# A change to a kernel

A Trainium2 kernel in raw Bass. Each change is traced through the code before it is run; then its result is given, and at the end why.

## The inputs

From the reference program:

~~~python
kernel_name = 'mk_seq_postln_d1_jaxref_r4_a4bc7a'
~~~

The reference program's inputs, by name, type and shape:

~~~text
L0_attn_x: float32 [8, 2048, 256]
L0_attn_W_in: float32 [256, 1024]
L0_attn_conv_w: float32 [512, 1, 4]
L0_attn_conv_b: float32 [512]
L0_attn_W_xproj: float32 [512, 33]
L0_attn_A_log: float32 [512, 16]
L0_attn_D: float32 [512]
L0_attn_W_out: float32 [512, 256]
L0_ffn_w_gate: float32 [704, 256]
L0_ffn_w_up: float32 [704, 256]
L0_ffn_w_down: float32 [256, 704]
~~~

## The kernel

This version passes the check below. Parts that the changes do not touch are left out, as marked.

~~~python
from contextlib import ExitStack
import concourse.bass as bass
from concourse import mybir
ALU = mybir.AluOpType
ACT = mybir.ActivationFunctionType
AX_X = mybir.AxisListType.X
F32 = mybir.dt.float32
F32R = mybir.dt.float32r
BF16 = mybir.dt.bfloat16
P = 128
TPS = 4
ST = TPS * P
EPS = 1e-5
QB = 16
TWO22 = 4194304.0
TIE = 1.0 - 2.0 ** -24
HALF_STEP = 1.5 * TWO22
def at_least(eng, sem, value):
    if isinstance(value, int) and value <= 0:
        return
    eng.wait_ge(sem, value)
def capped(value, top):
    return min(value, top) if isinstance(value, int) else value
def block_kernel(nc, x, x_t, W_in, conv_w, conv_b, W_xproj, D_skip, W_out, w_gate, w_up, w_down, out):
    B, L, DM = x.shape
    DI = W_in.shape[1] // 2
    NS = (W_xproj.shape[1] - 1) // 2
    NX = W_xproj.shape[1]
    KC = conv_w.shape[2]
    FF = w_gate.shape[0]
    KM = DM // P
    NB = DI // P
    SPS = L // ST
    NSUP = B * SPS
    NT = NSUP * TPS
    FC = FF // P
    FR = FF - FC * P
    H3 = 3 * NS
    QX = DM // QB
    QH = FF // QB
# ... lines 41 to 44 left out
    with ExitStack() as ctx:
        def sb(name, shape, dt=F32):
            return ctx.enter_context(nc.sbuf_tensor(name, shape, dt))
        def sem(name):
            return ctx.enter_context(nc.semaphore(name))
# ... lines 50 to 59 left out
        dsk = sb("dsk", [P, NB])
# ... lines 61 to 63 left out
        szr = sb("szr", [P, NB, SPS, ST])
        xcr = sb("xcr", [P, NB, SPS, ST])
        ctr = sb("ctr", [H3, SPS, ST], F32R)
        r1 = sb("r1", [P, TPS, DM])
        xin = sb("xin", [P, KM, ST])
        xt_hi = sb("xt_hi", [P, KM, ST], F32R)
        xt_lo = sb("xt_lo", [P, KM, ST], F32R)
# ... lines 71 to 82 left out
        hcat = sb("hcat", [H3, DI], F32R)
# ... lines 84 to 104 left out
        pgu = ctx.enter_context(nc.psum_tensor("pgu", [P, 3 * 512], F32))
        pa = ctx.enter_context(nc.psum_tensor("pa", [P, 512], F32))
        pb = ctx.enter_context(nc.psum_tensor("pb", [P, 512], F32))
        pc = ctx.enter_context(nc.psum_tensor("pc", [P, 512], F32))
        pd = ctx.enter_context(nc.psum_tensor("pd", [P, 512], F32))
        pe_ = ctx.enter_context(nc.psum_tensor("pe_", [P, 512], F32))
# ... lines 111 to 123 left out
        xin_landed = sem("xin_landed")
        xt_h = sem("xt_h")
        xt_l = sem("xt_l")
# ... lines 127 to 133 left out
        xc_saved = [sem("xc_saved0"), sem("xc_saved1")]
# ... lines 135 to 137 left out
        ssm_added = sem("ssm_added")
        z_pe = sem("z_pe")
        z_ready = sem("z_ready")
# ... lines 141 to 148 left out
        h_ready = sem("h_ready")
        ct_pe = sem("ct_pe")
        ct_ready = sem("ct_ready")
        y_pe = sem("y_pe")
        yd_done = sem("yd_done")
        g_ready = sem("g_ready")
        xres_landed = [sem("xres_landed0"), sem("xres_landed1")]
        o_pe = sem("o_pe")
# ... lines 157 to 187 left out
        NWEIGHTS = 7
        flat_sz = szr[:, :, :, :].rearrange("p a b c -> p (a b c)")
        flat_xc = xcr[:, :, :, :].rearrange("p a b c -> p (a b c)")
        GW = (FC + 1) * DM
# ... lines 192 to 198 left out
        GQ = GW // QB
# ... lines 200 to 206 left out
        W_DONE = {(half, n): count for half, n, count in W_STEPS}
        def blocks(ap):
            return ap.rearrange("p (n k) -> p n k", k=QB)
        def spread(ap):
            return ap.unsqueeze(2).broadcast_to([P, ap.shape[1], QB])
        def walk(body, fori, last=1):
            for s in range(2):
                body(-SPS, s, -1, s)
            with fori(2, SPS) as s:
                body(-SPS, s, -1, s)
            for s in range(SPS):
                body(s, s + SPS, 0, s)
            with fori(1, B - last) as b:
                for s in range(SPS):
                    body(b * SPS + s, b * SPS + s + SPS, b, s)
            for b in range(B - last, B):
                for s in range(SPS):
                    body(b * SPS + s, b * SPS + s + SPS, b, s)
            for s in range(2):
                body(NSUP + s, NSUP + SPS + s, B, s)
        def wait_apart(eng, *waits):
            waits = [(sm, v if isinstance(v, int) else eng.to_reg(v)) for sm, v in waits
                     if not (isinstance(v, int) and v <= 0)]
            eng.wait_ge(id_ready, 2)
            for sm, v in waits:
                eng.wait_ge(sm, v)
        def exists(number, top=NT):
            return not isinstance(number, int) or 0 <= number < top
        def ring_place(s, j):
            if j > 0:
                return j - 1, s
            return NB - 1, ((s + SPS - 1) % SPS if isinstance(s, int) else s - 1)
        def late_y(j, s):
            return j == 0 and isinstance(s, int) and s == 0
        def tail_here(j, s, sg):
            return exists(sg - 1, NSUP) and j == (0 if late_y(0, s) else 1)
        block = ctx.enter_context(nc.Block())
        @block.sync
        def _(q):
            for raw, w in ((raw_g, w_gate), (raw_u, w_up)):
                v = raw.rearrange("p (c k) -> p c k", c=FC + 1)
                q.dma_start(v[:, 0:FC, :], w[0:FC * P, :].rearrange("(c p) k -> p c k", p=P))\
                    .then_inc(gu_landed, 16)
                q.dma_start(v[0:FR, FC, :], w[FC * P:FF, :]).then_inc(gu_landed, 16)
            q.dma_start(raw_in.rearrange("p (k n) -> p k n", k=KM),
                        W_in.rearrange("(k p) n -> p k n", p=P)).then_inc(w_landed, 16)
            q.dma_start(raw_d.rearrange("p (m k) -> p m k", m=KM),
                        w_down.rearrange("(m p) k -> p m k", p=P)).then_inc(w_landed, 16)
            q.dma_start(wout[:, :, :], W_out.rearrange("(c p) n -> p c n", p=P)).then_inc(w_landed, 16)
            q.dma_start(wxp[:, :, :], W_xproj.rearrange("(c p) n -> p c n", p=P)).then_inc(w_landed, 16)
            q.dma_start(cw[:, :, :], conv_w.rearrange("(c p) a k -> p c (a k)", p=P)).then_inc(w_landed, 16)
            with nc.allow_non_contiguous_dma(reason="512 values, once"):
                q.dma_start(cb[:, :], conv_b.rearrange("(c p) -> p c", p=P)).then_inc(w_landed, 16)
                q.dma_start(dsk[:, :], D_skip.rearrange("(c p) -> p c", p=P)).then_inc(w_landed, 16)
            q.dma_start(xin[:, :, :], xcols[0]).then_inc(xin_landed, 16)
            def body(i, sg, b, s):
                for j in range(TPS):
                    u, w = 4 * sg + j, 4 * i + j
                    v, to, tz = u - 1, w - 4, w - 8
                    if exists(to + 1):
                        at_least(q, r_done, to)
                        q.dma_start(xres[:, (j + 1) % 2, :], xtile[to + 1])\
                            .then_inc(xres_landed[(j + 1) % 2], 16)
                    if j == 1 and exists(sg, NSUP) and not (isinstance(sg, int) and sg == NSUP - 1):
                        q.wait_ge(xt_h, 2 * sg + 2)
                        q.wait_ge(xt_l, 2 * sg + 2)
                        q.dma_start(xin[:, :, :], xcols[sg + 1]).then_inc(xin_landed, 16)
                    if exists(v):
                        jb, sb_ = ring_place(s, j)
                        wait_apart(q, (xc_ready, v + 1), (yd_done, w))
                        q.dma_start(xcr[:, jb, sb_, :], xcs[:, jb % 2, :]).then_inc(xc_saved[jb % 2], 16)
                    if exists(tz):
                        q.wait_ge(out_ready, tz + 1)
                        q.dma_start(of[tz], outb[:, j % 2, :]).then_inc(out_saved[j % 2], 16)
            walk(body, q.Fori, last=2)
            for k in range(2):
                q.wait_ge(out_saved[k], 16 * (NT // 2))
        @block.gpsimd
        def _(pool):
# ... lines 286 to 294 left out
            for n, width in enumerate(W_WIDTH):
                pool.wait_ge(wq_link, W_DONE[2, n])
                pool.tensor_tensor(blocks(quant_w[n][:, 0:width]), blocks(w_big[n][:, 0:width]),
                                   spread(w_small[n][1][:, 0:width // QB]), ALU.mult).then_inc(wq_ready, 1)
            def gate(i, j, s, w):
                pool.wait_ge(yd_done, w + 1)
                pool.wait_ge(z_ready, w + 1)
                pool.tensor_tensor(g[:, s % 2, j, :], g[:, s % 2, j, :], szr[:, j, s, :], ALU.mult)\
                    .then_inc(g_ready, 1)
            def body(i, sg, b, s):
                for j in range(TPS):
                    u, w = 4 * sg + j, 4 * i + j
                    v, to, tx, tg, td, tz = u - 1, w - 4, w - 5, w - 6, w - 7, w - 8
                    p1, p2 = exists(sg, NSUP), exists(i, NSUP)
                    if p2 and not late_y(j, s):
                        gate(i, j, s, w)
                    if p1:
                        wait_apart(pool, (conv, 2 * u))
                        if isinstance(s, int) and s == 0:
                            pool.memset(xps[:, 0:KC - 1], 0.0).then_inc(hist_set, 1)
                        else:
                            pool.tensor_copy(xps[:, 0:KC - 1], hist[:, j, :]).then_inc(hist_set, 1)
                    if exists(tx):
                        pool.wait_ge(xq_link, 6 * tx + 6)
                        at_least(pool, xq_pe, tx)
                        pool.tensor_tensor(blocks(xv[:, :]), blocks(xnq[:, :]), spread(qsx[:, 1, :]),
                                           ALU.mult).then_inc(xprod_done, 1)
                    if j == 0 and exists(v):
                        st = sg - 1
                        wait_apart(pool, (ssm_added, 4 * st + 4), (ct_pe, st))
                        c_in = ssm[:, :, 1 + NS:NX]
                        c2 = ccat[:, :, :].rearrange("p t (a n) -> p t a n", a=3)
                        pool.tensor_copy(c2[:, :, 0, :].bitcast(F32R), c_in)
                        pool.tensor_copy(c2[:, :, 2, :].bitcast(F32R), c_in).then_inc(cc_hi, 1)
                        pool.wait_ge(cc_hi, st + 1)
                        pool.tensor_tensor(c2[:, :, 1, :].bitcast(F32R), c_in, c2[:, :, 0, :], ALU.subtract)\
                            .then_inc(cc_ready, 1)
                    if exists(to):
                        wait_apart(pool, (mv1_done, to + 1), (r1_ready, to))
                        pool.tensor_scalar(rs1[:, :], mv1[:, 1:2], EPS, None, ALU.add).then_inc(rs1_eps, 1)
                        pool.wait_ge(rs1_eps, to + 1)
                        pool.tensor_tensor(rs1[:, :], rs1[:, :], nhalf[:, :], ALU.pow).then_inc(rs1_done, 1)
                        wait_apart(pool, (rs1_done, to + 1))
                        pool.tensor_scalar(nm1[:, :], mv1[:, 0:1], rs1[:, :], -1.0, ALU.mult, ALU.mult)\
                            .then_inc(nm1_done, 1)
                    if p1:
                        wait_apart(pool, (hist_set, u + 1), (xp_copied, u + 1))
                        pool.tensor_copy(hist[:, j, :], xps[:, ST:ST + KC - 1])
                        wait_apart(pool, (first_tap, u + 1))
                        pool.tensor_tensor(acc[:, :], acc[:, :], tap0[:, :], ALU.add).then_inc(tap_done, 1)
                    if exists(tg):
                        pool.wait_ge(hq_link, 6 * tg + 6)
                        pool.tensor_tensor(blocks(hbuf[:, FF:2 * FF]), blocks(hnq[:, :]),
                                           spread(qsh[:, 1, :]), ALU.mult).then_inc(hprod_done, 1)
                    if exists(td):
                        wait_apart(pool, (mv2_done, td + 1), (out_ready, td))
                        pool.tensor_scalar(rs2[:, :], mv2[:, 1:2], EPS, None, ALU.add).then_inc(rs2_eps, 1)
                        pool.wait_ge(rs2_eps, td + 1)
                        pool.tensor_tensor(rs2[:, :], rs2[:, :], nhalf[:, :], ALU.pow).then_inc(rs2_done, 1)
                        wait_apart(pool, (rs2_done, td + 1))
                        pool.tensor_scalar(nm2[:, :], mv2[:, 0:1], rs2[:, :], -1.0, ALU.mult, ALU.mult)\
                            .then_inc(nm2_done, 1)
                    if p2 and late_y(j, s):
                        gate(i, j, s, w)
            walk(body, pool.Fori)
        def weight_groups():
            groups = []
            for n, base in ((0, 0), (1, FF)):
                for k in range(KM):
                    rows = [(c, P if c < FC else FR) for c in range(FC + 1)]
                    for part in (rows[0:4], rows[4:]):
                        pieces = [(quant_w[n][0:m, c * DM + k * P:c * DM + (k + 1) * P], m)
                                  for c, m in part]
                        width = sum(m for _, m in part)
                        lo = base + part[0][0] * P
                        groups.append((P, pieces, wgu_hi[:, k, lo:lo + width], wgu_lo[:, k, lo:lo + width]))
            for c in range(FC + 1):
                m = P if c < FC else FR
                pieces = [(quant_w[2][:, h * FF + c * P:h * FF + c * P + m], P) for h in range(KM)]
                groups.append((m, pieces, wd_hi[0:m, c, :], wd_lo[0:m, c, :]))
            return groups
        W_GROUPS = weight_groups()
        W_NEEDS = [1] * 4 + [2] * 4 + [3] * (FC + 1)
        @block.tensor
        def _(pe):
# ... lines 380 to 392 left out
            def split_product(bank, n, pairs):
                for m, (lhsT, rhs) in enumerate(pairs):
                    mm = pe.matmul(bank, lhsT, rhs, start=(m == 0), stop=(m == len(pairs) - 1))
                return mm
            def y_product(j, s, b, i, w, ssm_before):
                wait_apart(pe, (h_ready, b + 1), (ct_ready, i + 1), (yd_done, w), (ssm_added, ssm_before))
                pe.matmul(pc[:, :], hcat[:, j * P:(j + 1) * P], ctr[:, s, :], start=True, stop=True)\
                    .then_inc(y_pe, 1)
            def projection(bank, cols):
                return split_product(bank, ST, [(win_hi[:, k, cols], xt_hi[:, k, :]) for k in range(KM)]
                                     + [(win_hi[:, k, cols], xt_lo[:, k, :]) for k in range(KM)]
                                     + [(win_lo[:, k, cols], xt_hi[:, k, :]) for k in range(KM)])
            def z_product(j, s, u, sg):
                at_least(pe, z_ready, u)
                if j == 0:
                    pe.wait_ge(xt_l, 2 * sg + 2)
                projection(pb[:, :], slice(DI + j * P, DI + (j + 1) * P)).then_inc(z_pe, 1)
            def partial_state(sg, y_before):
                pe.wait_ge(dB_ready, sg)
                pe.wait_ge(xct_copied, 4 * sg)
                pe.wait_ge(ssm_added, 4 * sg)
                at_least(pe, yd_done, y_before)
                for t in range(TPS):
                    mm = pe.matmul(pc[0:H3, :], dB[:, t, :], xct[:, t, :],
                                   start=(t == 0), stop=(t == TPS - 1))
                mm.then_inc(h_pe, 1)
            def transposed_c(sg, xp_before, xct_before):
                wait_apart(pe, (cc_ready, sg), (xp_copied, xp_before), (xct_copied, xct_before))
                for t in range(TPS):
                    mm = pe.transpose(pa[0:H3, t * P:(t + 1) * P], ccat[:, t, :], ident[:, :])
                mm.then_inc(ct_pe, 1)
            def output_projection(i, j, s, to, td):
                pe.wait_ge(g_ready, 4 * i)
                at_least(pe, hqT_hi, 2 * td + 2)
                at_least(pe, hqT_lo, 2 * td + 2)
                at_least(pe, r_done, to)
                for c in range(NB):
                    mm = pe.matmul(pd[:, 0:DM], g[:, (s + 1) % 2, c, j * P:(j + 1) * P],
                                   wout[:, c, :], start=(c == 0), stop=(c == NB - 1))
                mm.then_inc(o_pe, 1)
            def transposed_x(td, tx):
                pe.wait_ge(xprod_done, tx + 1)
                at_least(pe, hqT_hi, 2 * td + 1)
                at_least(pe, hqT_lo, 2 * td + 1)
                at_least(pe, xqT_lo, tx)
                for c in range(KM):
                    mm = pe.transpose(pe_[:, c * P:(c + 1) * P], xv[:, c * P:(c + 1) * P], ident[:, :])
                mm.then_inc(xq_pe, 1)
            def transposed_conv(j, jb, sg, u, v, p1):
                pe.wait_ge(xc_ready, v + 1)
                if p1:
                    pe.wait_ge(xp_copied, u + 1)
                if j == 1:
                    at_least(pe, ct_ready, sg)
                for t in range(TPS):
                    mm = pe.transpose(pa[:, t * P:(t + 1) * P], xcs[:, jb % 2, t * P:(t + 1) * P],
                                      ident[:, :])
                mm.then_inc(xct_pe, 1)
            def state_projection(j, jb, s, sg, v, w):
                pe.wait_ge(xc_ready, v + 1)
                at_least(pe, yd_done, w if late_y(j, s) else w + 1)
                at_least(pe, ssm_added, v)
                if j == 1:
                    at_least(pe, h_added, sg)
                for t in range(TPS):
                    mm = pe.matmul(pc[:, t * NX:(t + 1) * NX], xcs[:, jb % 2, t * P:(t + 1) * P],
                                   wxp[:, jb, :], start=True, stop=True)
                mm.then_inc(ssm_pe, 1)
# ... lines 461 to 471 left out
            def gate_and_up(tg):
                pe.wait_ge(xqT_hi, tg + 1)
                pe.wait_ge(xqT_lo, tg + 1)
                at_least(pe, h_done, tg)
                for lo in range(0, 2 * FF, 512):
                    hi_ = min(lo + 512, 2 * FF)
                    pairs = [(xqT[:, k, :], wgu_hi[:, k, lo:hi_]) for k in range(KM)] \
                        + [(xqT[:, k, :], wgu_lo[:, k, lo:hi_]) for k in range(KM)] \
                        + [(xqT[:, KM + k, :], wgu_hi[:, k, lo:hi_]) for k in range(KM)]
                    mm = split_product(pgu[:, lo:hi_], hi_ - lo, pairs)
                mm.then_inc(gu_pe, 1)
            def body(i, sg, b, s):
                for j in range(TPS):
                    u, w = 4 * sg + j, 4 * i + j
                    v, to, tx, tg, td, tz = u - 1, w - 4, w - 5, w - 6, w - 7, w - 8
                    p1, p2 = exists(sg, NSUP), exists(i, NSUP)
                    jb = (j - 1) % NB
                    after_late = j == 1 and late_y(0, s)
                    if p2 and not late_y(j, s) and not after_late:
                        y_product(j, s, b, i, w, capped(v, NT))
                    if exists(tg) and not after_late:
                        gate_and_up(tg)
                    if exists(td):
                        pe.wait_ge(hprod_done, td + 1)
# ... lines 496 to 504 left out
                            mm = pe.transpose(pd[:, (n - 4) * P:(n - 3) * P],
                                              hbuf[:, FF + n * P:FF + (n + 1) * P], ident[:, :])
                        mm.then_inc(hq_pe, 1)
                    if p2 and after_late:
                        y_product(j, s, b, i, w, capped(v, NT))
                    if p1:
                        if j == 0:
                            pe.wait_ge(xt_l, 2 * sg + 2)
                        at_least(pe, xct_copied, v)
                        at_least(pe, xp_copied, u)
                        if j == 1 and late_y(0, s):
                            at_least(pe, ct_ready, sg)
                        projection(pa[:, :], slice(j * P, (j + 1) * P)).then_inc(xp_pe, 1)
                    if not late_y(j, s) and p1:
                        z_product(j, s, u, sg)
                    if j != 1 and exists(v):
                        state_projection(j, jb, s, sg, v, w)
                    if exists(to):
                        output_projection(i, j, s, to, td)
                    if exists(tx):
                        transposed_x(td, tx)
                    if j == 1 and tail_here(j, s, sg):
                        partial_state(sg, w + 1)
                        transposed_c(sg, u + 1, v)
                    if j != 1 and exists(v):
                        transposed_conv(j, jb, sg, u, v, p1)
                    if exists(td):
                        down_projection(to, td)
                    if j == 1 and exists(v):
                        state_projection(j, jb, s, sg, v, w)
                        transposed_conv(j, jb, sg, u, v, p1)
                    if late_y(j, s) and p1:
                        z_product(j, s, u, sg)
                    if j == 0 and tail_here(j, s, sg):
                        partial_state(sg, w)
                        transposed_c(sg, u + 1 if p1 else u, u)
                    if late_y(j, s) and exists(tg + 1):
                        gate_and_up(tg + 1)
                    if p2 and late_y(j, s):
                        y_product(j, s, b, i, w, u)
            walk(body, pe.Fori)
        @block.scalar
        def _(act):
            act.wait_ge(w_landed, 16 * NWEIGHTS)
            act.activation(win_hi[:, :, :].rearrange("p k n -> p (k n)"), raw_in, ACT.Copy).then_inc(win_h, 1)
            for n, width in enumerate(W_WIDTH):
                act.wait_ge(wq_link, W_DONE[1, n])
                act.activation(w_big[n][:, 0:width], quant_w[n][:, 0:width], ACT.Abs, scale=TWO22)\
                    .then_inc(wbig_ready, 1)
            for n, (rows, pieces, hi, _) in enumerate(W_GROUPS):
                act.wait_ge(wt_pe, n + 1)
                act.activation(hi, (pa, pb)[n % 2][0:rows, 0:hi.shape[1]], ACT.Copy).then_inc(wt_hi, 1)
            def silu_table():
                act.activation(warm[:, :], ident[:, 0:1], ACT.Silu)
            def silu_z(i, j, s, u, w):
                act.wait_ge(z_pe, u + 1)
                if exists(i, NSUP):
                    act.wait_ge(g_ready, w + 1)
                act.activation(szr[:, j, s, :], pb[:, :], ACT.Silu).then_inc(z_ready, 1)
            def xc_copy(j, jb, v):
                act.wait_ge(xct_pe, v + 1)
                act.activation(xct[:, :, jb * P:(jb + 1) * P],
                               pa[:, :].rearrange("p (t n) -> p t n", t=TPS), ACT.Copy)\
                    .then_inc(xct_copied, 1)
            def c_copy(j, s, sg):
                act.wait_ge(ct_pe, sg)
                act.activation(ctr[:, ring_place(s, 0)[1], :], pa[0:H3, :], ACT.Copy).then_inc(ct_ready, 1)
            def softplus(sg):
                st = sg - 1
                act.wait_ge(ssm_added, 4 * st + 4)
                at_least(act, d_ready, st)
                act.activation(sp[:, 0, :], ssm[:, :, 0], ACT.Abs).then_inc(sp_link, 1)
                act.wait_ge(sp_link, 3 * st + 1)
                act.activation(sp[:, 1, :], sp[:, 0, :], ACT.Exp, scale=-1.0).then_inc(sp_link, 1)
                act.wait_ge(sp_link, 3 * st + 2)
                act.activation(sp[:, 2, :], sp[:, 1, :], ACT.Ln, bias=1.0).then_inc(sp_link, 1)
            def body(i, sg, b, s):
                for j in range(TPS):
                    u, w = 4 * sg + j, 4 * i + j
                    v, to, tx, tg, td, tz = u - 1, w - 4, w - 5, w - 6, w - 7, w - 8
                    p1 = exists(sg, NSUP)
                    jb = (j - 1) % NB
                    if j == 0 and p1:
                        act.wait_ge(xin_landed, 16 * (sg + 1))
                        at_least(act, z_pe, u)
                        for k in range(KM):
                            act.activation(xt_hi[:, k, :], xin[:, k, :], ACT.Copy).then_inc(xt_h, 1)
                    if exists(td):
                        act.wait_ge(hq_pe, 2 * td + 1)
                        act.activation(hqT[:, 0:4, :], pe_[:, :].rearrange("p (c n) -> p c n", c=4), ACT.Copy)\
                            .then_inc(hqT_hi, 1)
                        act.wait_ge(hq_pe, 2 * td + 2)
                        act.activation(hqT[:, 4:6, :], pd[:, 0:2 * P].rearrange("p (c n) -> p c n", c=2),
                                       ACT.Copy).then_inc(hqT_hi, 1)
                    if exists(tg):
                        act.wait_ge(gu_pe, tg + 1)
                        at_least(act, hq_link, 6 * tg)
                        act.activation(hbuf[:, 0:FF], pgu[:, 0:FF], ACT.Silu).then_inc(sg_ready, 1)
                    if exists(tx):
                        act.wait_ge(xq_link, 6 * tx + 4)
# ... lines 605 to 615 left out
                        at_least(act, xc_ready, u)
                        act.activation(acc[:, :], pa[:, :], ACT.Identity, bias=cb[:, j:j + 1],
                                       scale=cw[:, j, KC - 1:KC]).then_inc(xp_copied, 1)
                    if not late_y(j, s) and p1:
                        silu_z(i, j, s, u, w)
                    if p1:
                        act.wait_ge(xp_copied, u + 1)
                        act.wait_ge(hist_set, u + 1)
                        act.activation(tap0[:, :], xps[:, 0:ST], ACT.Copy, scale=cw[:, j, 0:1])\
                            .then_inc(first_tap, 1)
                    if exists(tx):
                        act.wait_ge(xq_pe, tx + 1)
                        act.activation(xqT[:, 0:KM, :], pe_[:, 0:DM].rearrange("p (c n) -> p c n", c=KM), ACT.Copy)\
                            .then_inc(xqT_hi, 1)
# ... lines 630 to 645 left out
                        softplus(sg)
                        silu_table()
                        c_copy(j, s, sg)
                    if late_y(j, s) and p1:
                        silu_z(i, j, s, u, w)
                    if exists(to):
                        act.wait_ge(nm1_done, to + 1)
                        act.activation(r1[:, j, :], r1[:, j, :], ACT.Identity, bias=nm1[:, :], scale=rs1[:, :])\
                            .then_inc(r1_ready, 1)
                    if j == 0 and exists(v) and not late_y(j, s):
                        softplus(sg)
                        silu_table()
            walk(body, act.Fori)
        @block.vector
        def _(dve):
            def q_absmax(src, small):
                return dve.tensor_reduce(small[0], blocks(src), AX_X, ALU.max, apply_absolute_value=True)
            def q_scale(small):
                return dve.tensor_scalar(small[1], small[0], 1.0 / 6.0, 1e-12, ALU.mult, ALU.max)
            def q_inverse(small):
                return dve.reciprocal(small[2], small[1])
            def q_divide(src, small, v):
                return dve.scalar_tensor_tensor(blocks(v), blocks(src), -TIE, spread(small[2]),
                                                ALU.mult, ALU.mult)
            def q_add(v, big):
                return dve.scalar_tensor_tensor(v, big, HALF_STEP, v, ALU.max, ALU.add)
            def q_take(v, big, q):
                return dve.scalar_tensor_tensor(q, big, HALF_STEP, v, ALU.max, ALU.subtract)
# ... lines 674 to 680 left out
            def wlink(ins):
                count[0] += 1
                ins.then_inc(wq_link, 1)
                dve.wait_ge(wq_link, count[0])
# ... lines 685 to 702 left out
                    .then_inc(wt_lo, 1)
            small_x = [qsx[:, r, :] for r in range(3)]
            small_h = [qsh[:, r, :] for r in range(3)]
            def y_skip(i, j, s, w):
                dve.wait_ge(y_pe, w + 1)
                dve.wait_ge(xc_saved[j % 2], 16 * (2 * i + j // 2 + 1))
                at_least(dve, o_pe, 4 * i - 4)
                dve.scalar_tensor_tensor(g[:, s % 2, j, :], xcr[:, j, s, :], dsk[:, j:j + 1], pc[:, :],
                                         ALU.mult, ALU.add).then_inc(yd_done, 1)
            def delta_b(sg):
                st = sg - 1
                dve.wait_ge(sp_link, 3 * st + 3)
                dve.scalar_tensor_tensor(delta[:, :], ssm[:, :, 0], 0.0, sp[:, 2, :],
                                         ALU.max, ALU.add).then_inc(d_ready, 1)
                dve.wait_ge(d_ready, st + 1)
                at_least(dve, h_pe, st)
                dve.tensor_tensor(
                    dB[:, :, :].rearrange("p t (a n) -> p t a n", a=3),
                    ssm[:, :, 1:1 + NS].unsqueeze(2).broadcast_to([P, TPS, 3, NS]),
                    delta[:, :].unsqueeze(2).unsqueeze(3).broadcast_to([P, TPS, 3, NS]),
                    ALU.mult).then_inc(dB_ready, 1)
            def add_state(sg, s, b):
                st = sg - 1
                dve.wait_ge(h_pe, st + 1)
                at_least(dve, h_added, st)
                dve.tensor_tensor(hacc[:, :], hacc[:, :], pc[0:H3, :], ALU.add).then_inc(h_added, 1)
                if isinstance(s, int) and s == 0:
                    dve.wait_ge(h_added, st + 1)
                    dve.tensor_scalar(hcat[:, :], hacc[:, :], 1.0 / L, None, ALU.mult)\
                        .then_inc(h_link, 1)
                    dve.wait_ge(h_link, 2 * b + 1)
                    dve.scalar_tensor_tensor(hcat[2 * NS:H3, :], hacc[2 * NS:H3, :], 1.0 / L,
                                             hcat[2 * NS:H3, :], ALU.mult, ALU.subtract)\
                        .then_inc(h_ready, 1)
                    dve.wait_ge(h_ready, b + 1)
                    dve.memset(hacc[:, :], 0.0).then_inc(h_link, 1)
                    dve.wait_ge(h_link, 2 * b + 2)
            def add_projection(j, v, sg):
                dve.wait_ge(ssm_pe, v + 1)
                view = pc[:, 0:TPS * NX].rearrange("p (t n) -> p t n", t=TPS)
                if j == 1:
                    at_least(dve, dB_ready, sg)
                    at_least(dve, cc_ready, sg)
                    dve.tensor_copy(ssm[:, :, :], view).then_inc(ssm_added, 1)
                else:
                    dve.wait_ge(ssm_added, v)
                    dve.tensor_tensor(ssm[:, :, :], ssm[:, :, :], view, ALU.add).then_inc(ssm_added, 1)
            def body(i, sg, b, s):
                for j in range(TPS):
                    u, w = 4 * sg + j, 4 * i + j
                    v, to, tx, tg, td, tz = u - 1, w - 4, w - 5, w - 6, w - 7, w - 8
                    p1, p2 = exists(sg, NSUP), exists(i, NSUP)
                    jb = (j - 1) % NB
                    h = hbuf[:, FF:2 * FF]
                    def tap(k):
                        if not exists(v):
                            return
                        if k == 1:
                            dve.wait_ge(tap_done, v + 1)
                        else:
                            dve.wait_ge(conv, 2 * v + 1)
                        dve.scalar_tensor_tensor(acc[:, :], xps[:, k:k + ST], cw[:, jb, k:k + 1], acc[:, :],
                                                 ALU.mult, ALU.add).then_inc(conv, 1)
                    if j == 0 and p1:
                        for k in range(KM):
                            dve.wait_ge(xt_h, 2 * sg + k + 1)
                            dve.tensor_tensor(xt_lo[:, k, :], xin[:, k, :], xt_hi[:, k, :],
                                              ALU.subtract).then_inc(xt_l, 1)
                    if p2 and not late_y(j, s):
                        y_skip(i, j, s, w)
                    if exists(tx):
                        wait_apart(dve, (r1_ready, tx + 1))
                        q_absmax(r1[:, (j - 1) % TPS, :], small_x).then_inc(xq_link, 1)
# ... lines 776 to 798 left out
                    if exists(tg):
                        dve.wait_ge(sg_ready, tg + 1)
                        at_least(dve, hq_pe, 2 * tg)
                        dve.tensor_tensor(h, hbuf[:, 0:FF], pgu[:, FF:2 * FF], ALU.mult).then_inc(h_done, 1)
                    if exists(tx):
                        dve.wait_ge(xq_link, 6 * tx + 5)
                        q_take(xv[:, :], xbig[:, :], xnq[:, :]).then_inc(xq_link, 1)
                    if j == 1 and tail_here(j, s, sg):
                        delta_b(sg)
                    if exists(tg):
                        dve.wait_ge(h_done, tg + 1)
                        q_absmax(h, small_h).then_inc(hq_link, 1)
                    if j != 1 and exists(v):
# ... lines 812 to 857 left out
                        dve.bn_aggr(mv2[:, :], st2[:, :]).then_inc(mv2_done, 1)
                    if j == 0 and tail_here(j, s, sg):
                        add_state(sg, s, b)
                    if p2 and late_y(j, s):
                        y_skip(i, j, s, w)
            walk(body, dve.Fori)
_INS = ['L0_attn_x', 'L0_attn_W_in', 'L0_attn_conv_w', 'L0_attn_conv_b', 'L0_attn_W_xproj', 'L0_attn_D',
        'L0_attn_W_out', 'L0_ffn_w_gate', 'L0_ffn_w_up', 'L0_ffn_w_down']
def kernel(**inputs):
    import numpy as _np
    import concourse.bacc as _bacc
    from concourse import mybir as _mybir
    from concourse.bass_utils import run_bass_kernel_spmd as _run
    nc = _bacc.Bacc("TRN2", target_bir_lowering=False, num_devices=1)
    arrays, args = {}, []
    for name in _INS:
        a = _np.ascontiguousarray(inputs[name])
        arrays[f"in_{name}_dram"] = a
        args.append(nc.dram_tensor(f"in_{name}_dram", a.shape, _mybir.dt.from_np(a.dtype), kind="ExternalInput").ap())
    xs = inputs['L0_attn_x']
    nb, nl, nd = xs.shape
    x_t = _np.ascontiguousarray(_np.transpose(_np.reshape(xs, (nb, nl // ST, ST, nd // P, P)), (0, 1, 4, 3, 2)))
    arrays["in_x_t_dram"] = x_t
    args.insert(1, nc.dram_tensor("in_x_t_dram", x_t.shape, _mybir.dt.from_np(x_t.dtype), kind="ExternalInput").ap())
    shape = inputs['L0_attn_x'].shape
    args.append(nc.dram_tensor("out_0_dram", shape, _mybir.dt.float32, kind="ExternalOutput").ap())
    block_kernel(nc, *args)
    r = _run(nc, [arrays], core_ids=[0])
    return r.results[0]["out_0_dram"]
~~~

## The check

Each version is built for the chip and then run in the instruction-level simulator with its race detector on. The run must end, and the outputs must be finite and agree with the reference within bounds. A version can fail by a data race, a semaphore race, a deadlock, NaN or inf, wrong values, a read of memory that it has not written, or a refusal by the build. The simulator fills memory that was never written with NaN and refuses most reads of bytes that still belong to an earlier tile.

## Change 1, to the kernel above

~~~diff
--- before.py
+++ after.py
@@ -236,10 +236,15 @@
             if j > 0:
                 return j - 1, s
             return NB - 1, ((s + SPS - 1) % SPS if isinstance(s, int) else s - 1)
-        def late_y(j, s):
-            return j == 0 and isinstance(s, int) and s == 0
+        def seq_start(s):
+            return isinstance(s, int) and s == 0
         def tail_here(j, s, sg):
-            return exists(sg - 1, NSUP) and j == (0 if late_y(0, s) else 1)
+            return exists(sg - 1, NSUP) and j == (0 if seq_start(s) else 1)
+        def y_place(i, j, s, b):
+            jy, sy = ring_place(s, j)
+            if j > 0:
+                return i, jy, sy, b
+            return i - 1, jy, sy, (b - 1 if seq_start(s) else b)
         block = ctx.enter_context(nc.Block())
         @block.sync
         def _(q):
@@ -267,9 +272,9 @@
                         at_least(q, r_done, to)
                         q.dma_start(xres[:, (j + 1) % 2, :], xtile[to + 1])\
                             .then_inc(xres_landed[(j + 1) % 2], 16)
-                    if j == 1 and exists(sg, NSUP) and not (isinstance(sg, int) and sg == NSUP - 1):
-                        q.wait_ge(xt_h, 2 * sg + 2)
-                        q.wait_ge(xt_l, 2 * sg + 2)
+                    if j == 0 and exists(sg, NSUP) and not (isinstance(sg, int) and sg == NSUP - 1):
+                        q.wait_ge(xt_h, sg + 1)
+                        q.wait_ge(xt_l, sg + 1)
                         q.dma_start(xin[:, :, :], xcols[sg + 1]).then_inc(xin_landed, 16)
                     if exists(v):
                         jb, sb_ = ring_place(s, j)
@@ -296,18 +301,20 @@
                 pool.wait_ge(wq_link, W_DONE[2, n])
                 pool.tensor_tensor(blocks(quant_w[n][:, 0:width]), blocks(w_big[n][:, 0:width]),
                                    spread(w_small[n][1][:, 0:width // QB]), ALU.mult).then_inc(wq_ready, 1)
-            def gate(i, j, s, w):
-                pool.wait_ge(yd_done, w + 1)
-                pool.wait_ge(z_ready, w + 1)
-                pool.tensor_tensor(g[:, s % 2, j, :], g[:, s % 2, j, :], szr[:, j, s, :], ALU.mult)\
+            def gate(i, j, s, b, wy):
+                _, jy, sy, _ = y_place(i, j, s, b)
+                pool.wait_ge(yd_done, wy + 1)
+                pool.wait_ge(z_ready, wy + 1)
+                pool.tensor_tensor(g[:, sy % 2, jy, :], g[:, sy % 2, jy, :], szr[:, jy, sy, :], ALU.mult)\
                     .then_inc(g_ready, 1)
             def body(i, sg, b, s):
                 for j in range(TPS):
                     u, w = 4 * sg + j, 4 * i + j
                     v, to, tx, tg, td, tz = u - 1, w - 4, w - 5, w - 6, w - 7, w - 8
-                    p1, p2 = exists(sg, NSUP), exists(i, NSUP)
-                    if p2 and not late_y(j, s):
-                        gate(i, j, s, w)
+                    p1, p2 = exists(sg, NSUP), exists(w - 1)
+                    mid_y = j == 1 and seq_start(s)
+                    if p2 and not mid_y:
+                        gate(i, j, s, b, w - 1)
                     if p1:
                         wait_apart(pool, (conv, 2 * u))
                         if isinstance(s, int) and s == 0:
@@ -319,6 +326,8 @@
                         at_least(pool, xq_pe, tx)
                         pool.tensor_tensor(blocks(xv[:, :]), blocks(xnq[:, :]), spread(qsx[:, 1, :]),
                                            ALU.mult).then_inc(xprod_done, 1)
+                    if p2 and mid_y:
+                        gate(i, j, s, b, w - 1)
                     if j == 0 and exists(v):
                         st = sg - 1
                         wait_apart(pool, (ssm_added, 4 * st + 4), (ct_pe, st))
@@ -354,8 +363,6 @@
                         wait_apart(pool, (rs2_done, td + 1))
                         pool.tensor_scalar(nm2[:, :], mv2[:, 0:1], rs2[:, :], -1.0, ALU.mult, ALU.mult)\
                             .then_inc(nm2_done, 1)
-                    if p2 and late_y(j, s):
-                        gate(i, j, s, w)
             walk(body, pool.Fori)
         def weight_groups():
             groups = []
@@ -394,9 +401,10 @@
                 for m, (lhsT, rhs) in enumerate(pairs):
                     mm = pe.matmul(bank, lhsT, rhs, start=(m == 0), stop=(m == len(pairs) - 1))
                 return mm
-            def y_product(j, s, b, i, w, ssm_before):
-                wait_apart(pe, (h_ready, b + 1), (ct_ready, i + 1), (yd_done, w), (ssm_added, ssm_before))
-                pe.matmul(pc[:, :], hcat[:, j * P:(j + 1) * P], ctr[:, s, :], start=True, stop=True)\
+            def y_product(i, j, s, b, wy, ssm_before):
+                iy, jy, sy, by = y_place(i, j, s, b)
+                wait_apart(pe, (h_ready, by + 1), (ct_ready, iy + 1), (yd_done, wy), (ssm_added, ssm_before))
+                pe.matmul(pc[:, :], hcat[:, jy * P:(jy + 1) * P], ctr[:, sy, :], start=True, stop=True)\
                     .then_inc(y_pe, 1)
             def projection(bank, cols):
                 return split_product(bank, ST, [(win_hi[:, k, cols], xt_hi[:, k, :]) for k in range(KM)]
@@ -405,7 +413,7 @@
             def z_product(j, s, u, sg):
                 at_least(pe, z_ready, u)
                 if j == 0:
-                    pe.wait_ge(xt_l, 2 * sg + 2)
+                    pe.wait_ge(xt_l, sg + 1)
                 projection(pb[:, :], slice(DI + j * P, DI + (j + 1) * P)).then_inc(z_pe, 1)
             def partial_state(sg, y_before):
                 pe.wait_ge(dB_ready, sg)
@@ -448,9 +456,9 @@
                     mm = pe.transpose(pa[:, t * P:(t + 1) * P], xcs[:, jb % 2, t * P:(t + 1) * P],
                                       ident[:, :])
                 mm.then_inc(xct_pe, 1)
-            def state_projection(j, jb, s, sg, v, w):
+            def state_projection(j, jb, s, sg, v, y_before):
                 pe.wait_ge(xc_ready, v + 1)
-                at_least(pe, yd_done, w if late_y(j, s) else w + 1)
+                at_least(pe, yd_done, y_before)
                 at_least(pe, ssm_added, v)
                 if j == 1:
                     at_least(pe, h_added, sg)
@@ -484,12 +492,12 @@
                 for j in range(TPS):
                     u, w = 4 * sg + j, 4 * i + j
                     v, to, tx, tg, td, tz = u - 1, w - 4, w - 5, w - 6, w - 7, w - 8
-                    p1, p2 = exists(sg, NSUP), exists(i, NSUP)
+                    p1, p2 = exists(sg, NSUP), exists(w - 1)
                     jb = (j - 1) % NB
-                    after_late = j == 1 and late_y(0, s)
-                    if p2 and not late_y(j, s) and not after_late:
-                        y_product(j, s, b, i, w, capped(v, NT))
-                    if exists(tg) and not after_late:
+                    mid_y = j == 1 and seq_start(s)
+                    if p2 and not mid_y:
+                        y_product(i, j, s, b, w - 1, capped(v, NT))
+                    if exists(tg):
                         gate_and_up(tg)
                     if exists(td):
                         pe.wait_ge(hprod_done, td + 1)
@@ -505,26 +513,26 @@
                             mm = pe.transpose(pd[:, (n - 4) * P:(n - 3) * P],
                                               hbuf[:, FF + n * P:FF + (n + 1) * P], ident[:, :])
                         mm.then_inc(hq_pe, 1)
-                    if p2 and after_late:
-                        y_product(j, s, b, i, w, capped(v, NT))
                     if p1:
                         if j == 0:
-                            pe.wait_ge(xt_l, 2 * sg + 2)
+                            pe.wait_ge(xt_l, sg + 1)
                         at_least(pe, xct_copied, v)
                         at_least(pe, xp_copied, u)
-                        if j == 1 and late_y(0, s):
+                        if j == 1 and seq_start(s):
                             at_least(pe, ct_ready, sg)
                         projection(pa[:, :], slice(j * P, (j + 1) * P)).then_inc(xp_pe, 1)
-                    if not late_y(j, s) and p1:
+                    if p1 and not mid_y:
                         z_product(j, s, u, sg)
+                    if mid_y and p2:
+                        y_product(i, j, s, b, w - 1, capped(v, NT))
                     if j != 1 and exists(v):
                         state_projection(j, jb, s, sg, v, w)
                     if exists(to):
                         output_projection(i, j, s, to, td)
                     if exists(tx):
                         transposed_x(td, tx)
-                    if j == 1 and tail_here(j, s, sg):
-                        partial_state(sg, w + 1)
+                    if tail_here(j, s, sg) and j == 1:
+                        partial_state(sg, w)
                         transposed_c(sg, u + 1, v)
                     if j != 1 and exists(v):
                         transposed_conv(j, jb, sg, u, v, p1)
@@ -533,15 +541,11 @@
                     if j == 1 and exists(v):
                         state_projection(j, jb, s, sg, v, w)
                         transposed_conv(j, jb, sg, u, v, p1)
-                    if late_y(j, s) and p1:
+                    if mid_y and p1:
                         z_product(j, s, u, sg)
-                    if j == 0 and tail_here(j, s, sg):
+                    if tail_here(j, s, sg) and j == 0:
                         partial_state(sg, w)
                         transposed_c(sg, u + 1 if p1 else u, u)
-                    if late_y(j, s) and exists(tg + 1):
-                        gate_and_up(tg + 1)
-                    if p2 and late_y(j, s):
-                        y_product(j, s, b, i, w, u)
             walk(body, pe.Fori)
         @block.scalar
         def _(act):
@@ -556,11 +560,15 @@
                 act.activation(hi, (pa, pb)[n % 2][0:rows, 0:hi.shape[1]], ACT.Copy).then_inc(wt_hi, 1)
             def silu_table():
                 act.activation(warm[:, :], ident[:, 0:1], ACT.Silu)
-            def silu_z(i, j, s, u, w):
-                act.wait_ge(z_pe, u + 1)
-                if exists(i, NSUP):
-                    act.wait_ge(g_ready, w + 1)
-                act.activation(szr[:, j, s, :], pb[:, :], ACT.Silu).then_inc(z_ready, 1)
+            def silu_z(j, s, v, w):
+                jz, sz = ring_place(s, j)
+                act.wait_ge(z_pe, v + 1)
+                at_least(act, g_ready, w)
+                act.activation(szr[:, jz, sz, :], pb[:, :], ACT.Silu).then_inc(z_ready, 1)
+            def split_x(sg):
+                act.wait_ge(xin_landed, 16 * (sg + 1))
+                at_least(act, z_pe, 4 * sg)
+                act.activation(xt_hi[:, :, :], xin[:, :, :], ACT.Copy).then_inc(xt_h, 1)
             def xc_copy(j, jb, v):
                 act.wait_ge(xct_pe, v + 1)
                 act.activation(xct[:, :, jb * P:(jb + 1) * P],
@@ -571,6 +579,7 @@
                 act.activation(ctr[:, ring_place(s, 0)[1], :], pa[0:H3, :], ACT.Copy).then_inc(ct_ready, 1)
             def softplus(sg):
                 st = sg - 1
+                act.preload_act_table_set("natural_log_exp_and_others")
                 act.wait_ge(ssm_added, 4 * st + 4)
                 at_least(act, d_ready, st)
                 act.activation(sp[:, 0, :], ssm[:, :, 0], ACT.Abs).then_inc(sp_link, 1)
@@ -584,11 +593,7 @@
                     v, to, tx, tg, td, tz = u - 1, w - 4, w - 5, w - 6, w - 7, w - 8
                     p1 = exists(sg, NSUP)
                     jb = (j - 1) % NB
-                    if j == 0 and p1:
-                        act.wait_ge(xin_landed, 16 * (sg + 1))
-                        at_least(act, z_pe, u)
-                        for k in range(KM):
-                            act.activation(xt_hi[:, k, :], xin[:, k, :], ACT.Copy).then_inc(xt_h, 1)
+                    mid_y = j == 1 and seq_start(s)
                     if exists(td):
                         act.wait_ge(hq_pe, 2 * td + 1)
                         act.activation(hqT[:, 0:4, :], pe_[:, :].rearrange("p (c n) -> p c n", c=4), ACT.Copy)\
@@ -596,6 +601,8 @@
                         act.wait_ge(hq_pe, 2 * td + 2)
                         act.activation(hqT[:, 4:6, :], pd[:, 0:2 * P].rearrange("p (c n) -> p c n", c=2),
                                        ACT.Copy).then_inc(hqT_hi, 1)
+                    if exists(v) and not mid_y:
+                        silu_z(j, s, v, w)
                     if exists(tg):
                         act.wait_ge(gu_pe, tg + 1)
                         at_least(act, hq_link, 6 * tg)
@@ -616,13 +623,13 @@
                         at_least(act, xc_ready, u)
                         act.activation(acc[:, :], pa[:, :], ACT.Identity, bias=cb[:, j:j + 1],
                                        scale=cw[:, j, KC - 1:KC]).then_inc(xp_copied, 1)
-                    if not late_y(j, s) and p1:
-                        silu_z(i, j, s, u, w)
                     if p1:
                         act.wait_ge(xp_copied, u + 1)
                         act.wait_ge(hist_set, u + 1)
                         act.activation(tap0[:, :], xps[:, 0:ST], ACT.Copy, scale=cw[:, j, 0:1])\
                             .then_inc(first_tap, 1)
+                    if exists(v) and mid_y:
+                        silu_z(j, s, v, w)
                     if exists(tx):
                         act.wait_ge(xq_pe, tx + 1)
                         act.activation(xqT[:, 0:KM, :], pe_[:, 0:DM].rearrange("p (c n) -> p c n", c=KM), ACT.Copy)\
@@ -646,15 +653,16 @@
                         softplus(sg)
                         silu_table()
                         c_copy(j, s, sg)
-                    if late_y(j, s) and p1:
-                        silu_z(i, j, s, u, w)
                     if exists(to):
                         act.wait_ge(nm1_done, to + 1)
                         act.activation(r1[:, j, :], r1[:, j, :], ACT.Identity, bias=nm1[:, :], scale=rs1[:, :])\
                             .then_inc(r1_ready, 1)
-                    if j == 0 and exists(v) and not late_y(j, s):
+                    if j == 0 and exists(v) and not seq_start(s):
                         softplus(sg)
                         silu_table()
+                    if j == 3 and exists(sg + 1, NSUP):
+                        split_x(sg + 1)
+            split_x(0)
             walk(body, act.Fori)
         @block.vector
         def _(dve):
@@ -703,12 +711,16 @@
                     .then_inc(wt_lo, 1)
             small_x = [qsx[:, r, :] for r in range(3)]
             small_h = [qsh[:, r, :] for r in range(3)]
-            def y_skip(i, j, s, w):
-                dve.wait_ge(y_pe, w + 1)
-                dve.wait_ge(xc_saved[j % 2], 16 * (2 * i + j // 2 + 1))
-                at_least(dve, o_pe, 4 * i - 4)
-                dve.scalar_tensor_tensor(g[:, s % 2, j, :], xcr[:, j, s, :], dsk[:, j:j + 1], pc[:, :],
+            def y_skip(i, j, s, b, wy):
+                iy, jy, sy, _ = y_place(i, j, s, b)
+                dve.wait_ge(y_pe, wy + 1)
+                dve.wait_ge(xc_saved[jy % 2], 16 * (2 * iy + jy // 2 + 1))
+                at_least(dve, o_pe, 4 * iy - 4)
+                dve.scalar_tensor_tensor(g[:, sy % 2, jy, :], xcr[:, jy, sy, :], dsk[:, jy:jy + 1], pc[:, :],
                                          ALU.mult, ALU.add).then_inc(yd_done, 1)
+            def rest_of_x(sg):
+                dve.wait_ge(xt_h, sg + 1)
+                dve.tensor_tensor(xt_lo[:, :, :], xin[:, :, :], xt_hi[:, :, :], ALU.subtract).then_inc(xt_l, 1)
             def delta_b(sg):
                 st = sg - 1
                 dve.wait_ge(sp_link, 3 * st + 3)
@@ -751,8 +763,9 @@
                 for j in range(TPS):
                     u, w = 4 * sg + j, 4 * i + j
                     v, to, tx, tg, td, tz = u - 1, w - 4, w - 5, w - 6, w - 7, w - 8
-                    p1, p2 = exists(sg, NSUP), exists(i, NSUP)
+                    p1, p2 = exists(sg, NSUP), exists(w - 1)
                     jb = (j - 1) % NB
+                    mid_y = j == 1 and seq_start(s)
                     h = hbuf[:, FF:2 * FF]
                     def tap(k):
                         if not exists(v):
@@ -763,13 +776,8 @@
                             dve.wait_ge(conv, 2 * v + 1)
                         dve.scalar_tensor_tensor(acc[:, :], xps[:, k:k + ST], cw[:, jb, k:k + 1], acc[:, :],
                                                  ALU.mult, ALU.add).then_inc(conv, 1)
-                    if j == 0 and p1:
-                        for k in range(KM):
-                            dve.wait_ge(xt_h, 2 * sg + k + 1)
-                            dve.tensor_tensor(xt_lo[:, k, :], xin[:, k, :], xt_hi[:, k, :],
-                                              ALU.subtract).then_inc(xt_l, 1)
-                    if p2 and not late_y(j, s):
-                        y_skip(i, j, s, w)
+                    if p2 and not mid_y:
+                        y_skip(i, j, s, b, w - 1)
                     if exists(tx):
                         wait_apart(dve, (r1_ready, tx + 1))
                         q_absmax(r1[:, (j - 1) % TPS, :], small_x).then_inc(xq_link, 1)
@@ -805,6 +813,8 @@
                         q_take(xv[:, :], xbig[:, :], xnq[:, :]).then_inc(xq_link, 1)
                     if j == 1 and tail_here(j, s, sg):
                         delta_b(sg)
+                    if p2 and mid_y:
+                        y_skip(i, j, s, b, w - 1)
                     if exists(tg):
                         dve.wait_ge(h_done, tg + 1)
                         q_absmax(h, small_h).then_inc(hq_link, 1)
@@ -858,8 +868,9 @@
                         dve.bn_aggr(mv2[:, :], st2[:, :]).then_inc(mv2_done, 1)
                     if j == 0 and tail_here(j, s, sg):
                         add_state(sg, s, b)
-                    if p2 and late_y(j, s):
-                        y_skip(i, j, s, w)
+                    if j == 3 and exists(sg + 1, NSUP):
+                        rest_of_x(sg + 1)
+            rest_of_x(0)
             walk(body, dve.Fori)
 _INS = ['L0_attn_x', 'L0_attn_W_in', 'L0_attn_conv_w', 'L0_attn_conv_b', 'L0_attn_W_xproj', 'L0_attn_D',
         'L0_attn_W_out', 'L0_ffn_w_gate', 'L0_ffn_w_up', 'L0_ffn_w_down']
~~~

### Trace

1. The diff in order.
- `late_y` becomes `seq_start`, and `y_place` maps a slot to the previous block's place.
- sync: the `xin` reload moves from j == 1 to j == 0 and waits `xt_h`, `xt_l` >= sg + 1.
- gpsimd: `gate` handles w - 1 (`g`, `szr`, `g_ready`).
- tensor: `y_product` handles w - 1 (`pc`, `hcat`, `ctr`); `z_product`, `state_projection`, `partial_state` and `gate_and_up` get new waits or places.
- scalar: `silu_z` handles v (`pb`, `szr`); new `split_x` at j == 3 for sg + 1, plus a call before the walk; a table preload in `softplus`.
- vector: `y_skip` handles w - 1; new `rest_of_x` at j == 3 for sg + 1, plus a call before the walk. The split and its subtraction are now one instruction each.

2. `y_place`. At i = 0, s = 0, j = 0, w - 1 = -1 and `exists(w - 1)` is false. At j = 1, number 0 gives (0, 0, 0, b). At s = 0, j = 0 of a later b it gives (i - 1, NB - 1, SPS - 1, b - 1). In the tail, i = NSUP, j = 0 has w - 1 = NT - 1, the last product; j = 1 does not exist. Each number is handled once.

3. Is `hcat` rewritten while the lagged product still reads it? At s = 0, j = 0, PE issues `y_product`, then `partial_state`, which increments `h_pe`. `add_state` waits `h_pe` >= st + 1 before writing `hcat`. The Trainium skill's TensorE page says matmuls start and complete in program order, so the read is finished. The j = 1 product waits `h_ready` >= b + 1 and sees the new state.

4. `ctr[SPS - 1]`, read at s = 0, j = 0, is rewritten by `c_copy` after `ct_pe` >= sg. `transposed_c` comes after `y_product` on PE, so this is ordered. At s > 0 the last read of `ctr[s - 1]` is in slot 0 and the transposes come in slot 1.

5. `szr` and `pb`. `silu_z` for v = u - 1 overwrites the place that gate w - 1 reads, and waits `g_ready` >= w, which includes that gate. `z_product(u)` waits `z_ready` >= u before it refills `pb`. Is the chain inside a slot circular? Normally `y_product`, `y_skip`, `gate`, `silu_z`, `z_product` follow in that order. In the mid slot the product follows the projection on PE, `y_skip` follows `q_take` on DVE, the gate follows the product into `xv`, and `silu_z` follows `tap0` on ACT. Every wait there looks to something earlier in the slot or in a previous slot.

6. `g`. `y_skip` waits `o_pe` >= 4*iy - 4, meaning super-tile iy - 2 is projected. At j = 1 that is 4i - 4; slot 3 of the previous super-tile has to = 4i - 5, which completes count 4i - 4. `output_projection` waits `g_ready` >= 4i, supplied by the gate of 4i - 1 in slot 0. `xcr` saves wait `yd_done` >= w, still the right number. The `xc_saved` threshold uses iy and jy, so parity and count hold.

7. `pc`. `state_projection` waits `yd_done` >= w, and w - 1 is the product of this slot, issued before it. `partial_state` has the same number. Negative w is skipped by `at_least`. After `partial_state` at s = 0, the next `y_product` is behind `h_ready`, itself behind `h_added`. Closed.

8. `xin`, `xt_hi`, `xt_lo` in the middle. `split_x(sg + 1)` waits `z_pe` >= 4*(sg + 1), so all projections and z products of sg have completed. The reload of `xin` waits `xt_h`, `xt_l` >= sg + 1, one increment per super-tile now, matching PE's `xt_l` >= sg + 1. The load of sg + 1 is issued in slot 0 and used in slot 3. The first trip: `split_x(0)` waits 16, issued by the load before the walk. Ordered.

9. The last trips of `split_x`. The guard is `if j == 3 and exists(sg + 1, NSUP):`, and `exists` returns `not isinstance(number, int) or 0 <= number < top`, so a register number always passes. Does a register sg ever equal NSUP - 1? `walk(body, act.Fori)` uses last = 1, so `fori(1, B - last)` runs b = 1 .. B - 2 with `sg = b * SPS + s + SPS`. At b = B - 2, s = SPS - 1: sg = (B - 2)*SPS + 2*SPS - 1 = NSUP - 1. With B = 4 and SPS = 4, for example, b = 2 and s = 3 give sg = 15 and NSUP = 16. The guard passes and `split_x(16)` is issued.

10. Is there a load to meet it? `split_x(NSUP)` waits `xin_landed` >= 16*(NSUP + 1). sync walks with `last=2`, so the body for sg = NSUP - 1 has an integer sg, and `not (isinstance(sg, int) and sg == NSUP - 1)` skips the load. The total is the first load plus sg = 0 .. NSUP - 2, NSUP loads, 16*NSUP. In the example that is 256 against a wait for 272. The count is never reached.

11. Could the loop be empty? B = 2 would make sync's `range(B - last, B)` repeat b = 0, so the passing code implies B >= 3 and the trip b = B - 2 >= 1 exists. The old split was at `exists(sg, NSUP)`, where sg = NSUP - 1 was legitimate; the + 1 is what crosses the end.

12. Consequence. ACT stops at slot 3 of sg = NSUP - 1 in the loop. DVE's `rest_of_x(NSUP)` waits `xt_h` >= NSUP + 1, which only that ACT instruction would give. The final b = B - 1 body and the tail never run on ACT; sync's final `out_saved` waits are not met.

13. Remaining: `preload_act_table_set` is a builder call whose behaviour no printed line settles; the Trainium skill has the set name holding both exp and ln. The lines left out (partly left out: body, down_projection) are not needed for step 10.

14. The lagged products and their buffers close. The prefetch past the last super-tile is met on every schedule, and no earlier fault is visible. The forecast is a hang, on ACT at `xin_landed` and on DVE at `xt_h`.

Verdict before the run: it deadlocks (chance of passing: 5 in 100).

### Result

The version deadlocked.

~~~text
DeadlockException: Deadlock detected!
simulate(): machine quiescent with 6 timeline(s) still parked — deadlock:
  The program has branches, so an instruction said to be still to come may never run.
  Core 0: ACT is stuck at I-10314 (RegisterAlu, just before kernel.py:571): xin_landed (Sem113) is 512 and must be >= 528. Everything found on this core that adds to it has run; SP I-781 (DMACopy, kernel.py:278) is the last in program order.
  Core 0: DVE is stuck at I-13465 (TensorTensor, kernel.py:723): xt_h (Sem114) is 32 and must be >= 33. ACT I-9464 (Activation, kernel.py:571) adds 1 on each pass of its loop, and ACT is stuck in that loop at I-10314; 3 more instructions would add to it.
  Core 0: PL is stuck at I-2457 (EventSemaphore, just before kernel.py:308): yd_done (Sem143) is 111 and must be >= 112. DVE I-11762 (TensorScalarPtr, kernel.py:719) adds 1 on each pass of its loop, and DVE is stuck in that loop at I-13465; 32 more instructions would add to it.
  Core 0: PE is stuck at I-6702 (EventSemaphore, just before kernel.py:466): xc_ready (Sem122) is 127 and must be >= 128. ACT I-9218 (Activation, kernel.py:617) adds 1 on each pass of its loop, and ACT is stuck in that loop at I-10314; 16 more instructions would add to it.
  Core 0: SP is stuck at I-848 (EventSemaphore, just before kernel.py:282): xc_ready (Sem122) is 127 and must be >= 128. ACT I-9218 (Activation, kernel.py:617) adds 1 on each pass of its loop, and ACT is stuck in that loop at I-10314; 16 more instructions would add to it.
~~~

## Trying a fix

Steps 9 and 10 found it. 512 = 16·32 and 528 = 16·33 put `NSUP` at 32: ACT waits in `split_x(32)`, DVE in `rest_of_x(32)`. Both guards need an integer `sg` at `NSUP - 1`; `last=2`, as sync has, supplies it and keeps every real prefetch.

~~~diff
--- before.py
+++ after.py
@@ -664,5 +664,5 @@
                         split_x(sg + 1)
             split_x(0)
-            walk(body, act.Fori)
+            walk(body, act.Fori, last=2)
         @block.vector
         def _(dve):
@@ -872,5 +872,5 @@
                         rest_of_x(sg + 1)
             rest_of_x(0)
-            walk(body, dve.Fori)
+            walk(body, dve.Fori, last=2)
 _INS = ['L0_attn_x', 'L0_attn_W_in', 'L0_attn_conv_w', 'L0_attn_conv_b', 'L0_attn_W_xproj', 'L0_attn_D',
         'L0_attn_W_out', 'L0_ffn_w_gate', 'L0_ffn_w_up', 'L0_ffn_w_down']
~~~

With b = B - 2 unrolled on ACT and DVE, `exists(sg + 1, NSUP)` is false at `sg = NSUP - 1`. The splits then number 32, as do the loads. Order and counts otherwise stay; both engines only get more unrolled code. The first run never reached the last sequence and the tail, where a second fault could hide. The printed guards for the last product, `w - 1 = NT - 1`, close there, so a pass is likely. Chance of passing: 85 in 100.

The patched version passed the check.

The run confirms that the splits on both engines now end on the last real super-tile and that the last sequence and the tail complete, as simulated; the patched version was not run on a chip. The try says that the first run never reached the last sequence. That is true of ACT and DVE only: the message shows SP and PE waiting for `xc_ready` >= 128, which is `v` = 127 in slot 0 of `sg` = 32, and PL waiting for `yd_done` >= 112 in the same slot. So three engines had entered the last sequence, and none could finish its first slot. The patch cures the fault: the surplus prefetches are gone. It keeps every real prefetch and every other part of the change, and only adds unrolled code. The two hunks were tested together, neither alone. Making `last=2` the default in `walk` would be another place to mend; it would also unroll more on PE and gpsimd, and it was not run.

## Why change 1 failed

The rule comes from the code: `exists` passes every register number, so a guard on sg + 1 stops the last trip only where sg is a Python integer there.

Before the change ACT and DVE tested `exists(sg, NSUP)`, and the largest register sg was still a real super-tile, so nothing had to be stopped inside the loop.

A chip would hang too: the Trainium skill's page on debugging hangs lists unsatisfiable semaphore waits as a usual cause.

The trace in hindsight. The forecast of a deadlock was right, for the right cause. Steps 9 and 10 decided it, and they hold: the smaller example there has the shape of the real counts. Step 12's account of where ACT and DVE stop is what the message prints.

Step 13 left `preload_act_table_set` open. The patched version keeps that call and it passed, so under the simulator that doubt closes; the pass also agrees with steps 2 to 7 on the lagged products. The trace named no second fault, and the run showed none. No deciding step rested on left-out lines.

To carry over. When a change moves work to a prefetch of sg + 1 inside a register loop, compute the largest register value that loop reaches. Check that a guard which always passes registers is not asked to stop the last trip, and count the producer's increments under its own loop split.
